# Whitening statistics moved to the tensor engine: column sums by matmul, the Gram matrix as two half-width matmuls, and the waits and scratch layout around them

A Trainium2 kernel in raw Bass, reviewed for correctness before it was run.

## The reference

~~~python
import numpy as np
import jax
import jax.numpy as jnp
def _softmax(x, axis=-1):
    return jax.nn.softmax(x, axis=axis)
def _gelu(x):
    return jax.nn.gelu(x, approximate=True)
def _silu(x):
    return jax.nn.silu(x)
def _sigmoid(x):
    return jax.nn.sigmoid(x)
def _layernorm(x, axis=-1, eps=1e-05):
    m = jnp.mean(x, axis=axis, keepdims=True)
    v = jnp.var(x, axis=axis, keepdims=True)
    return (x - m) / jnp.sqrt(v + eps)
def _scatter_add(tgt, idx, src, axis=0):
    return tgt.at[idx].add(src)
def _segment_sum(src, seg, n):
    return jax.ops.segment_sum(src, seg, n)
kernel_name = 'mk_conv_attn_hybrid_d2_conv_nhwc256_r4_900e4d'
def setup_inputs(seed: int=0):
    np.random.seed(seed)
    _w = jnp.asarray
    def _rec_inputs():
        import jax
        import jax.numpy as jnp
        _gk = jax.random.key(seed)
        x = -8.268e-05 + 0.9999 * jax.random.normal(jax.random.fold_in(_gk, 1), (16, 56, 56, 64), jnp.float32)
        return x
    x = _rec_inputs()
    def _L0_conv_setup():
        import jax, jax.numpy as jnp
        import numpy as np
        EPS = 1e-05
        M_PER_GROUP = 16
        ITER_NUM = 5
        def _iter_norm_whiten(x, gamma, beta):
            B, H, W, C = x.shape
            g = C // M_PER_GROUP
            m = M_PER_GROUP
            N = B * H * W
            xt = jnp.transpose(x, (3, 0, 1, 2)).reshape(C, N)
            mu = jnp.mean(xt, axis=1, keepdims=True)
            f = xt - mu
            fg = f.reshape(g, m, N)
            cov = jnp.einsum('gmn,gkn->gmk', fg, fg) / (jnp.float32(N) - 1.0)
            eye = jnp.eye(m, dtype=x.dtype)
            cov = (1.0 - EPS) * cov + EPS * eye
            trace = jnp.trace(cov, axis1=1, axis2=2)[:, None, None]
            sigma = cov / trace
            P = jnp.broadcast_to(eye, (g, m, m))
            for _ in range(ITER_NUM):
                P = (3.0 * P - P @ P @ P @ sigma) / 2.0
            wm = P / jnp.sqrt(trace)
            f_hat = jnp.einsum('gmk,gkn->gmn', wm, fg).reshape(C, B, H, W)
            out = jnp.transpose(f_hat, (1, 2, 3, 0))
            return gamma * out + beta
        key = jax.random.key(seed)
        k1, = jax.random.split(key, 1)
        x = jax.random.normal(k1, (16, 56, 56, 64), dtype=jnp.float32)
        gamma = jnp.ones((1, 1, 1, 64), dtype=jnp.float32)
        beta = jnp.zeros((1, 1, 1, 64), dtype=jnp.float32)
        return {'x': x, 'gamma': gamma, 'beta': beta}
    _L0_conv_all = _L0_conv_setup()
    _L0_conv_in = {k: v for k, v in _L0_conv_all.items() if k in ('gamma', 'beta')}
    del _L0_conv_all
    def _L1_attn_setup():
        import jax, jax.numpy as jnp
        import numpy as np
        WINDOW = 16
        EPS = 1e-05
        key = jax.random.key(seed)
        k1, = jax.random.split(key, 1)
        x = jax.random.normal(k1, (2, 4096, 64), dtype=jnp.float32)
        gamma = jnp.ones((64,), dtype=jnp.float32)
        beta = jnp.zeros((64,), dtype=jnp.float32)
        return {'x': x, 'gamma': gamma, 'beta': beta}
    _L1_attn_all = _L1_attn_setup()
    _L1_attn_in = {k: v for k, v in _L1_attn_all.items() if k in ('gamma', 'beta')}
    del _L1_attn_all
    def _L1_ffn_setup():
        import jax, jax.numpy as jnp
        import numpy as np
        NUM_EXPERTS = 8
        TOP_K = 2
        B, S, D = (8, 2048, 64)
        def _moe(tokens, router_w, w1, b1, w2, b2):
            N = tokens.shape[0]
            E = router_w.shape[0]
            logits = tokens.astype(jnp.float32) @ router_w.astype(jnp.float32).T
            probs = jax.nn.softmax(logits, axis=-1)
            rw, re = jax.lax.top_k(probs, TOP_K)
            if TOP_K > 1:
                rw = rw / jnp.maximum(rw.sum(-1, keepdims=True), 1e-12)
            rw = rw.astype(tokens.dtype)
            combine = jnp.zeros((N, E), tokens.dtype).at[jnp.arange(N)[:, None], re].set(rw)
            out = tokens
            for e in range(E):
                h = jax.nn.gelu(tokens @ w1[e] + b1[e], approximate=False)
                y = h @ w2[e] + b2[e]
                out = out + combine[:, e:e + 1] * y
            return out
        key = jax.random.key(seed)
        ks = jax.random.split(key, 4)
        scale = 1.0 / np.sqrt(D).astype(np.float32)
        return {'input_embeddings': jax.random.normal(ks[0], (B, S, D), jnp.float32), 'router_w': jax.random.normal(ks[1], (NUM_EXPERTS, D), jnp.float32) * scale, 'w1': jax.random.normal(ks[2], (NUM_EXPERTS, D, D), jnp.float32) * scale, 'b1': jnp.zeros((NUM_EXPERTS, D), jnp.float32), 'w2': jax.random.normal(ks[3], (NUM_EXPERTS, D, D), jnp.float32) * scale, 'b2': jnp.zeros((NUM_EXPERTS, D), jnp.float32)}
    _L1_ffn_all = _L1_ffn_setup()
    _L1_ffn_in = {k: v for k, v in _L1_ffn_all.items() if k in ('router_w', 'w1', 'b1', 'w2', 'b2')}
    del _L1_ffn_all
    return {'x': x, 'L0_conv_gamma': _L0_conv_in['gamma'], 'L0_conv_beta': _L0_conv_in['beta'], 'L1_attn_gamma': _L1_attn_in['gamma'], 'L1_attn_beta': _L1_attn_in['beta'], 'L1_ffn_router_w': _L1_ffn_in['router_w'], 'L1_ffn_w1': _L1_ffn_in['w1'], 'L1_ffn_b1': _L1_ffn_in['b1'], 'L1_ffn_w2': _L1_ffn_in['w2'], 'L1_ffn_b2': _L1_ffn_in['b2']}
def reference(x, L0_conv_gamma, L0_conv_beta, L1_attn_gamma, L1_attn_beta, L1_ffn_router_w, L1_ffn_w1, L1_ffn_b1, L1_ffn_w2, L1_ffn_b2):
    import jax
    import jax.numpy as jnp
    def _L0_conv_ref(x, gamma, beta):
        import jax, jax.numpy as jnp
        import numpy as np
        EPS = 1e-05
        M_PER_GROUP = 16
        ITER_NUM = 5
        def _iter_norm_whiten(x, gamma, beta):
            B, H, W, C = x.shape
            g = C // M_PER_GROUP
            m = M_PER_GROUP
            N = B * H * W
            xt = jnp.transpose(x, (3, 0, 1, 2)).reshape(C, N)
            mu = jnp.mean(xt, axis=1, keepdims=True)
            f = xt - mu
            fg = f.reshape(g, m, N)
            cov = jnp.einsum('gmn,gkn->gmk', fg, fg) / (jnp.float32(N) - 1.0)
            eye = jnp.eye(m, dtype=x.dtype)
            cov = (1.0 - EPS) * cov + EPS * eye
            trace = jnp.trace(cov, axis1=1, axis2=2)[:, None, None]
            sigma = cov / trace
            P = jnp.broadcast_to(eye, (g, m, m))
            for _ in range(ITER_NUM):
                P = (3.0 * P - P @ P @ P @ sigma) / 2.0
            wm = P / jnp.sqrt(trace)
            f_hat = jnp.einsum('gmk,gkn->gmn', wm, fg).reshape(C, B, H, W)
            out = jnp.transpose(f_hat, (1, 2, 3, 0))
            return gamma * out + beta
        return _iter_norm_whiten(x, gamma, beta)
    def _L1_attn_ref(x, gamma, beta):
        import jax, jax.numpy as jnp
        import numpy as np
        WINDOW = 16
        EPS = 1e-05
        B, N, D = x.shape
        w = WINDOW
        W = 2 * w + 1
        scale = D ** (-0.5)
        kv_pad = jnp.pad(x, ((0, 0), (w, w), (0, 0)))
        idx = jnp.arange(N)[:, None] + jnp.arange(W)[None, :]
        windows = kv_pad[:, idx]
        scores = jnp.einsum('bnd,bnwd->bnw', x, windows) * scale
        attn = jax.nn.softmax(scores, axis=-1)
        out = jnp.einsum('bnw,bnwd->bnd', attn, windows)
        mu = jnp.mean(out, axis=-1, keepdims=True)
        var = jnp.var(out, axis=-1, keepdims=True)
        out = (out - mu) * jax.lax.rsqrt(var + EPS) * gamma + beta
        return out
    def _L1_ffn_ref(input_embeddings, router_w, w1, b1, w2, b2):
        import jax, jax.numpy as jnp
        import numpy as np
        NUM_EXPERTS = 8
        TOP_K = 2
        B, S, D = (8, 2048, 64)
        def _moe(tokens, router_w, w1, b1, w2, b2):
            N = tokens.shape[0]
            E = router_w.shape[0]
            logits = tokens.astype(jnp.float32) @ router_w.astype(jnp.float32).T
            probs = jax.nn.softmax(logits, axis=-1)
            rw, re = jax.lax.top_k(probs, TOP_K)
            if TOP_K > 1:
                rw = rw / jnp.maximum(rw.sum(-1, keepdims=True), 1e-12)
            rw = rw.astype(tokens.dtype)
            combine = jnp.zeros((N, E), tokens.dtype).at[jnp.arange(N)[:, None], re].set(rw)
            out = tokens
            for e in range(E):
                h = jax.nn.gelu(tokens @ w1[e] + b1[e], approximate=False)
                y = h @ w2[e] + b2[e]
                out = out + combine[:, e:e + 1] * y
            return out
        b, s, d = input_embeddings.shape
        tokens = input_embeddings.reshape(b * s, d)
        return _moe(tokens, router_w, w1, b1, w2, b2).reshape(b, s, d)
    def _gn(v, G=32, eps=1e-05):
        B_, H_, W_, C_ = v.shape
        g = v.reshape(B_, H_, W_, G, C_ // G)
        m = jnp.mean(g, axis=(1, 2, 4), keepdims=True)
        s = jnp.var(g, axis=(1, 2, 4), keepdims=True)
        return ((g - m) / jnp.sqrt(s + eps)).reshape(v.shape)
    def _ln_c(v, eps=1e-06):
        m = jnp.mean(v, axis=-1, keepdims=True)
        s = jnp.var(v, axis=-1, keepdims=True)
        return (v - m) / jnp.sqrt(s + eps)
    def _ln_t(v, eps=1e-05):
        m = jnp.mean(v, axis=-1, keepdims=True)
        s = jnp.var(v, axis=-1, keepdims=True)
        return (v - m) / jnp.sqrt(s + eps)
    def _to_tokens(v):
        B_, H_, W_, C_ = v.shape
        return v.reshape(B_, H_ * W_, C_)
    def _from_tokens(t, like):
        return t.reshape(like.shape)
    x = _L0_conv_ref(x, L0_conv_gamma, L0_conv_beta)
    t = _to_tokens(x)
    t = t + _L1_attn_ref(_ln_t(t), L1_attn_gamma, L1_attn_beta)
    t = t + _L1_ffn_ref(_ln_t(t), L1_ffn_router_w, L1_ffn_w1, L1_ffn_b1, L1_ffn_w2, L1_ffn_b2)
    x = _from_tokens(t, x)
    return x
_drawn_inputs = setup_inputs
def setup_inputs(seed=0):
    import zlib
    import numpy as np
    out = dict(_drawn_inputs(seed))
    spreads = {'L0_conv_gamma': (1.0, 0.2),
     'L0_conv_beta': (0.0, 0.1),
     'L1_attn_gamma': (1.0, 0.2),
     'L1_attn_beta': (0.0, 0.1),
     'L1_ffn_b1': (0.0, 0.505),
     'L1_ffn_b2': (0.0, 0.322)}
    factors = {}
    for name, (base, spread) in spreads.items():
        noise = np.random.default_rng([zlib.crc32(name.encode()), seed]).standard_normal(out[name].shape)
        drawn = base * np.exp(spread * noise) if base else spread * noise
        out[name] = jnp.asarray(drawn.astype(out[name].dtype))
    for name, factor in factors.items():
        out[name] = (out[name] * factor).astype(out[name].dtype)
    return out
~~~

## The kernel before

This version passed the check below.

Parts that the change does not touch are left out, as marked.

~~~python
import concourse.bass as bass
from concourse import mybir
from contextlib import ExitStack
H = 2
BLK = 64
NB = 7
CH = NB * BLK
TAIL = (NB - 1) * BLK
MOVES = 2 * H
C = 64
WIN = 16
KEYS = BLK + 2 * WIN
E = 8
EM = E + 1
PARTS = 3
CP = 32
M_GROUP = 16
ITERS = 5
EPS_W = 1e-5
EPS_LN = 1e-5
SLOT2 = [0, 1, 0, 1, 0, 1, 2]
SLOT3 = [0, 1, 2, 0, 1, 2, 3]
NX = 4
ROUTE_STEPS = 19
ROUTE_FROM = 13
OUTSIDE = 16384.0
def hybrid_kernel(nc, x, g0, b0, g1, b1v, rw, w1, b1, w2, b2, k_eye, k_fold, k_group, k_block, k_band,
                  k_rank, k_sel, out):
    f32, bf16, f32r = mybir.dt.float32, mybir.dt.bfloat16, mybir.dt.float32r
    ALU, ACT, AX = mybir.AluOpType, mybir.ActivationFunctionType, mybir.AxisListType
    IMGS, HH, WW, _ = x.shape
    NP = IMGS // H
    TOK = HH * WW
    CPI = TOK // CH
    G = NP * CPI
    N = IMGS * TOK
    PTOK = H * TOK // 128
    assert CPI == 7 and G % 2 == 0 and NP >= NX and PTOK * 128 == H * TOK
    SCALE = float(C) ** -0.5
    CUT = 2 * C * (PTOK // 8)
    PIECES = [(0, CUT), (CUT, 2 * CUT), (2 * CUT, 3 * CUT), (3 * CUT, PTOK * C)]
    x_flat = x.rearrange("i a b c -> (i a b c)")
    x_pairs = x_flat.rearrange("(n p f) -> n p f", n=NP, p=128)
    x_tokens = x_flat.rearrange("(h g t c) -> g t h c", h=H, g=G, t=CH)
    out_tokens = out.rearrange("i a b c -> (i a b c)").rearrange("(h g t c) -> g t h c", h=H, g=G, t=CH)
    spill = nc.dram_tensor("tn_spill", (G, 128, CH), f32).ap()
    rows_xn = nc.dram_tensor("xn_rows", (NP, WIN + TOK + WIN, H, C), f32).ap()
    ctx = ExitStack()
    with ctx:
        def sb(name, shape, dt=f32):
            return ctx.enter_context(nc.sbuf_tensor(name, shape, dt))
        def pb(name, shape):
            return ctx.enter_context(nc.psum_tensor(name, shape, f32))
        def sem(name):
            return ctx.enter_context(nc.semaphore(name))
# ... lines 56 to 75 left out
        ARENA = 9016
        arena = sb("arena", [128, ARENA])
        def carve(at, shape, dt=f32, rows=128, base=arena, size=ARENA):
            n = 1
            for d in shape:
                n *= d
            cols = n if dt != bf16 else (n + 1) // 2
            assert at[0] + cols <= size, (at, n)
            view = base[0:rows, at[0]:at[0] + cols]
            at[0] += cols
            if dt != f32:
                view = view.bitcast(dt)
            if len(shape) == 2:
                view = view.rearrange("p (a b) -> p a b", a=shape[0])
            if len(shape) == 3:
                view = view.rearrange("p (a b c) -> p a b c", a=shape[0], b=shape[1])
            return view
        x1 = carve([0], [NX, PTOK * C], base=resid, size=G * CH)
        at = [4 * CH]
        colsum = carve(at, [NP, C])
        colsum2 = carve(at, [2, C])
        gram = carve(at, [C])
        srow = carve(at, [C])
        scol = carve(at, [1])
        outer = carve(at, [C])
        psig = carve(at, [2, C])
        pq = carve(at, [2, C])
        p15 = carve(at, [C])
        covd = carve(at, [C])
        small1 = carve(at, [16])
        rmat = carve(at, [C])
        sel_f = carve(at, [H * 4 * 128])
        w1_f = carve(at, [E * C])
        bias_f = carve(at, [H * C + C + 1])
        bias_p = carve(at, [PARTS, H * C + C + 2], bf16)
        wmean = carve(at, [4])
        fold = carve(at, [128])
        ones = carve(at, [128])
# ... lines 114 to 133 left out
        with nc.sbuf_tensor("yb", [128, CPI, NB, C + 1], f32) as yb:
# ... lines 135 to 140 left out
        prob = sb("prob", [KEYS, H, CH])
        sq = sb("sq", [128, 2, NB, C + 1])
        gated.append(sq[:, :, :, :].rearrange("p k b c -> p (k b c)")[:, 0:H * CH])
        t_s = sb("t_s", [128, 3, NB, C])
        tn_s = sb("tn_s", [128, 3, NB, C])
        tnt_s = sb("tnt_s", [128, 3, CH])
        st = sb("st", [128, NB, 6])
        sm = sb("sm", [128, 10, 3, NB])
        top = sb("top", [128, 5, NB * CPI])
        tn_rows = t_s[:, 0:2, :, :].rearrange("p k b c -> p k (b c)")
        p01 = pb("p01", [128, 2, 512])
        p2 = pb("p2", [128, 512])
        p34 = pb("p34", [128, 2, 512])
        p56 = pb("p56", [128, 2, 512])
        p7 = pb("p7", [128, 512])
        s_const, s_weights, s_x1 = sem("consts_in"), sem("weights_in"), [sem(f"x1_in{i}") for i in range(NX)]
        s_x1p = {n: [sem(f"x1_piece_in{n}_{i}") for i in range(3)] for n in (0, NP - 1)}
        s_zero, s_prep, s_prep_pool = sem("zeroed"), sem("prep_done"), sem("prep_pool")
        s_gram, s_colsum = sem("gram_done"), sem("colsum_done")
        s_cd, s_cp, s_ca = sem("chain_dve"), sem("chain_pe"), sem("chain_act")
        s_x2 = [sem(f"x2_in{i}") for i in range(7)]
        s_xt, s_xts, s_y, s_ys, s_yb = sem("xt"), sem("xt_copied"), sem("y"), sem("y_copied"), sem("yb")
        s_v, s_w, s_ln, s_r, s_n = sem("norm_steps"), sem("norm_var"), sem("norm_log"), sem("norm_rsqrt"), sem("norm_newton")
        s_red, s_xn = sem("pv_squares_summed"), sem("xn")
        s_xnt, s_kts = sem("xn_t"), sem("keys_copied")
        s_pad, s_xw, s_vd = sem("pads_zeroed"), sem("xn_rows_stored"), [sem(f"values_in{i}") for i in range(2)]
        s_s, s_p, s_o = sem("scores"), sem("probs"), sem("pv")
        s_sqy, s_sq, s_t = sem("y_squared"), sem("pv_squared"), sem("t_scaled")
        s_ws, s_wc, s_bc = sem("weight_sums"), sem("weights_centered"), sem("bias_centered")
        s_t2, s_tn, s_mr = sem("t2"), sem("tn"), sem("mean_scaled")
        s_tnt, s_tnts, s_l, s_ls = sem("tn_t"), sem("tn_t_copied"), sem("logits"), sem("logits_copied")
        s_sp = [sem(f"spilled{i}") for i in range(3)]
        s_top, s_gap, s_gexp, s_comb = sem("top_steps"), sem("top_gap"), sem("top_exp"), sem("combined")
        s_ti = [sem(f"tn_in{i}") for i in range(2)]
        s_tr = [sem(f"tn_rows_in{i}") for i in range(2)]
        s_hi, s_lo, s_cs, s_cpt = sem("tn_hi"), sem("tn_lo"), sem("comb_steps"), sem("comb_parts")
        s_ct, s_cts, s_ctd = sem("comb_t"), sem("comb_t_copied"), sem("comb_t_doubled")
        s_h, s_g, s_c, s_gm = sem("hidden"), sem("gelu"), sem("weights_spread"), sem("gated")
        s_l2, s_y3s, s_tt, s_fin = sem("second_layer"), sem("expert_sum_copied"), sem("back_t"), sem("fin")
        s_out = [sem(f"stored{i}") for i in range(2)]
        def wait(eng, s, n):
            if not isinstance(n, int) or n > 0:
                eng.wait_ge(s, n)
        def walk(eng, step, period, chunks, skew, after=lambda c: None):
            assert chunks % period == 0 and skew <= period
            for c in range(period):
                step(c, c, lambda d, c=c: d <= c)
# ... lines 188 to 190 left out
            for c in range(skew):
                step(chunks + c, c, lambda d, c=c: d > c)
                after(c)
        def pieces(tokens, g, tile):
            for h in range(H):
                yield (tile[:, 0:TAIL].rearrange("p (b h c) -> p b h c", b=NB // 2, h=H)[:, :, h],
                       tokens[g, 0:TAIL, h].rearrange("(b p) c -> p b c", p=128))
                yield tile[64 * h:64 * h + 64, TAIL:], tokens[g, TAIL:, h]
        def prv(c, d):
            return (c - d) % CPI
# ... lines 201 to 204 left out
        def sums(q):
            return (p7 if q % 2 == 0 else p56[:, 0])[:, 0:NB * (C + 1)]
        def norms(has):
            lo = 0 if has(0) else 1 if has(3) else 2
# ... lines 209 to 219 left out
        def route_at(g, slot):
            n = route_turn(g, slot)
            return (n // ROUTE_STEPS, n % ROUTE_STEPS - 1) if 0 <= n < NP * ROUTE_STEPS else (NP, None)
        LATE = 2
        blk = ctx.enter_context(nc.Block())
        @blk.sync
        def _(sp):
            def load(n):
                pieces = PIECES if n in s_x1p else [(0, PTOK * C)]
                for k, (lo, hi) in enumerate(pieces):
                    sp.dma_start(x1[:, n % NX, lo:hi], x_pairs[n][:, lo:hi])\
                      .then_inc(s_x1[n % NX] if k == len(pieces) - 1 else s_x1p[n][k], 16)
            for n in range(NX):
                load(n)
            for dst, src in ((eye[:, :], k_eye), (fold, k_fold), (group, k_group),
                             (block, k_block), (band[:, :], k_band),
                             (rank[:, :], k_rank.partition_broadcast(128)),
                             (gam0, g0.rearrange("a b c d -> (a b c d)").partition_broadcast(64)),
                             (bias_f[:, H * C:H * C + C], b0.rearrange("a b c d -> (a b c d)").partition_broadcast(128)),
                             (gam1[:, :], g1.partition_broadcast(128)),
                             (bet1[:, :], b1v.partition_broadcast(128))):
                sp.dma_start(dst, src).then_inc(s_const, 16)
            sp.wait_ge(s_zero, 1)
            for h in range(H):
                for p in range(PARTS):
                    r = CP * h + E * p
                    at_r = 64 * h + r + p
                    sp.dma_start(sel_f[at_r:at_r + E, :], k_sel[r:r + E, :]).then_inc(s_const, 16)
            for n in range(NX, NP):
                sp.wait_ge(s_gram, n + 1 - NX)
                sp.wait_ge(s_colsum, n + 1 - NX)
                load(n)
            def tokens_in2(g):
                wait(sp, s_xt, g - 2)
                for tile, tokens in pieces(x_tokens, g, x2[:, SLOT3[g % 7], :]):
                    sp.dma_start(tile, tokens).then_inc(s_x2[g % 7], 16)
            def rows_out(q):
                at_q = WIN + q % CPI * CH
                to = rows_xn[q // CPI, at_q:at_q + CH]
                sp.wait_ge(s_xn, q + 1)
                sp.dma_start(to[0:TAIL].rearrange("(b p) h c -> p b (h c)", p=128),
                             xn_s[:, 0:NB - 1, :].rearrange("p (b h) c -> p b (h c)", h=H)).then_inc(s_xw, 16)
                for h in range(H):
                    sp.dma_start(to[TAIL:, h], xn_s[64 * h:64 * h + 64, NB - 1, :]).then_inc(s_xw, 16)
            def values_in(q):
                at_q = q % CPI * CH
                sp.wait_ge(s_xw, 48 * min(q + 2, G))
                wait(sp, s_o, q - 1)
                for h in range(H):
                    sp.dma_start(values[q % 2][:, :, h, 0:C], windows(q // CPI, at_q, h)).then_inc(s_vd[q % 2], 16)
            for g in range(3):
                tokens_in2(g)
            sp.wait_ge(s_pad, 16 * 4)
            for g in range(G + 1):
                if g + 3 < G:
# ... lines 275 to 277 left out
                if g > 0:
                    values_in(g - 1)
            sp.wait_ge(s_xt, G)
            def rows(g, c):
                wait(sp, s_y3s, g - 1)
                sp.dma_start(tn_rows[:, c, :], spill[g]).then_inc(s_tr[c], 16)
            def step3(g, c, has):
                if has(0):
                    wait(sp, s_hi, g - 1)
                    wait(sp, s_lo, g - 1)
                    sp.dma_start(tn_in[:, c, :].rearrange("p (h n) -> p h n", h=H),
                                 spill[g].rearrange("(h p) n -> p h n", h=H)).then_inc(s_ti[c], 16)
                    if not isinstance(g, int):
                        rows(g, c)
                if has(2):
                    wait(sp, s_fin, g - 1)
                    for tile, tokens in pieces(out_tokens, g - 2, fin[:, c, :]):
                        sp.dma_start(tokens, tile).then_inc(s_out[c], 16)
            for c in range(2):
                sp.wait_ge(s_sp[c], 16)
                step3(c, c, lambda d: d == 0)
            for k in range(3):
                spilled = sum(1 for c in range(7) if SLOT2[c] == k) * NP
                sp.wait_ge(s_sp[k], 16 * spilled)
            sp.wait_ge(s_s, G)
            sp.wait_ge(s_t2, G)
            for c in range(2):
                rows(c, c)
            with sp.Fori(1, G // 2) as i:
                for c in range(2):
                    step3(i * 2 + c, c, lambda d: True)
            for c in range(2):
                step3(G + c, c, lambda d: d > 0)
            for c in range(2):
                sp.wait_ge(s_out[c], 16 * MOVES * (G // 2))
        @blk.gpsimd
        def _(pool):
            v = nc.gpsimd
            for dst, src in ((w1_f[0:64, :].rearrange("d (e f) -> d e f", e=E), w1.rearrange("e d f -> d e f")),
                             (w1_f[64:128, :].rearrange("d (e f) -> d e f", e=E), w1.rearrange("e d f -> d e f")),
                             (w2_s[:, :, :], w2.rearrange("(j e) f d -> (e f) j d", e=2)),
                             (b1_s[:, :], b1.rearrange("(j e) f -> (e f) j", e=2))):
                pool.dma_start(dst, src, allow_slow_non_contiguous=True).then_inc(s_weights, 16)
            v.memset(router[:, :, :], 0.0)
            v.memset(bias_f[:, 0:H * C], 0.0)
            v.memset(sel_f, 0.0)
            v.memset(bet0_rows[:, :], 0.0)
            v.memset(b2_p[:, :, :], 0.0)
            v.memset(ones_h[:, :], 1.0)
            v.memset(white[:, :, :], 0.0)
            v.memset(ones, 1.0)
            v.memset(v_a[:, :, :, C], 1.0)
            zeros = sq[0:WIN].rearrange("p k b c -> p (k b c)")[:, 0:NP // 2 * H * C]
            v.memset(zeros, 0.0).then_inc(s_zero, 1)
            pool.wait_ge(s_zero, 1)
            for half in range(2):
                for edge in (0, WIN + TOK):
                    pool.dma_start(rows_xn[half * (NP // 2):(half + 1) * (NP // 2), edge:edge + WIN].rearrange("n p h c -> p n (h c)"),
                                   zeros.rearrange("p (n c) -> p n c", n=NP // 2)).then_inc(s_pad, 16)
            for h in range(H):
                pool.dma_start(router[64 * h:64 * h + 64, h, :], rw.rearrange("e c -> c e"),
                               allow_slow_non_contiguous=True).then_inc(s_weights, 16)
                for d in range(2):
                    for p in range(PARTS):
                        r = H * CP * d + CP * h + EM * p
                        pool.dma_start(bias_f[r:r + E, C * h:C * h + C], b2).then_inc(s_weights, 16)
                        pool.dma_start(bias_f[r + E:r + EM, C * h:C * h + C], k_sel[0:1, 0:C]).then_inc(s_weights, 16)
            pool.wait_ge(s_weights, 16 * (4 + H * (1 + 4 * PARTS)))
            pool.wait_ge(s_const, 16 * 16)
            pool.wait_ge(s_bc, 3)
# ... lines 348 to 350 left out
            v.tensor_scalar(outside[:, :].rearrange("p (n q) -> p n q", q=BLK),
                            band[:, :].unsqueeze(1).to_broadcast([KEYS, 4 * H, BLK]), -1.0, OUTSIDE, ALU.add, ALU.mult)
            for p in range(PARTS):
                v.tensor_copy(bias_p[:, p, 0:H * C + C + 1], bias_f).then_inc(s_prep_pool, 1)
# ... lines 355 to 372 left out
            v.memset(keys_t[:, 0:WIN], 0.0)
            v.memset(keys_t[:, WIN + CPI * CH:], 0.0).then_inc(s_zero, 1)
            def step(g, c, has):
                if has(1):
                    q, cq = g - 1, prv(c, 1)
                    wait(pool, s_xn, g + 1 if has(0) else G)
                    ybc = yb[:, cq, :, 0:C]
                    v.tensor_tensor(ybc, ybc, bet1[:, :].unsqueeze(1).to_broadcast([128, NB, C]), ALU.add).then_inc(s_yb, 1)
                if has(3):
                    q, cq = g - 3, prv(c, 3)
# ... lines 383 to 387 left out
                    v.tensor_tensor(resid[:, bass.ds(q * CH, CH)].rearrange("p (b c) -> p b c", b=NB), t_s[:, sl],
                                    yb[:, cq, :, 0:C], ALU.add).then_inc(s_t2, 1)
            def after(c):
                if c == 2:
                    pool.wait_ge(s_s, G)
                    pool.wait_ge(s_o, G)
                    v.memset(ct_s, 0.0)
                    v.memset(cparts, 0.0).then_inc(s_zero, 1)
            walk(pool, step, 7, G, 4, after)
        @blk.scalar
        def _(act):
# ... lines 399 to 407 left out
            def step(g, c, has):
# ... lines 409 to 439 left out
                if has(5):
# ... lines 441 to 443 left out
                    if not isinstance(q, int) or q >= 2:
                        uses = sum(1 for k in range(prv(c, 5)) if SLOT2[k] == sl)
                        per = sum(1 for k in range(7) if SLOT2[k] == sl)
                        wait(act, s_sp[sl], 16 * (q // 7 * per + uses))
                    a.activation(tnt_s[:, sl, :], p56[:, 1, 0:CH], ACT.Copy).then_inc(s_tnts, 1)
                    wait(act, s_tnts, q + 1)
                    act.dma_start(spill[q], tnt_s[:, sl, :]).then_inc(s_sp[sl], 16)
# ... lines 451 to 454 left out
                if has(2):
                    q = g - 2
                    wait(act, s_s, q + 1)
                    a.activation(prob[:, :, :], p34[0:KEYS, :, 0:CH], ACT.Exp, scale=SCALE).then_inc(s_p, 1)
                lo, hi = norms(has)
                if lo < hi:
# ... lines 461 to 466 left out
            def gelu(g, c, j):
# ... lines 468 to 470 left out
                a.activation(hid[:, j % 2, :].rearrange("p (h n) -> p h n", h=H),
                             (p34 if j % 2 == 0 else p56)[:, :, 0:CH], ACT.Gelu, bias=b1_s[:, j:j + 1]).then_inc(s_g, 1)
            def double(g, c):
                wait(act, s_cts, g + 1)
# ... lines 475 to 486 left out
            def step3(g, c, has, i, first=0):
# ... lines 488 to 491 left out
                if has(0):
                    if not (isinstance(g, int) and g + 1 >= G):
                        high(g + 1, 1 - c, i + 1 + c)
                    gelu(g, c, 2)
                    gelu(g, c, 3)
                    share(G + 7 + g, 1)
                    if not (isinstance(g, int) and g + 1 >= G):
                        double(g + 1, 1 - c)
            for c in range(7):
# ... lines 501 to 505 left out
                if c == 4:
                    act.wait_ge(s_zero, 3)
                    double(0, 0)
                    share(G + 3, 1)
                    assert route_at(G + 3, 1) == (LATE, 11)
                if c == 5:
                    gelu(0, 0, 0)
            step3(0, 0, lambda d: d <= 0, 0, first=1)
            for g in range(1, G + 1):
                step3(g, g % 2, lambda d, g=g: d <= g < G + d, g // 2)
        @blk.vector
        def _(dve):
            v = nc.vector
            n_cd = [0]
            def link(ins):
                n_cd[0] += 1
                ins.then_inc(s_cd, 1)
                dve.wait_ge(s_cd, n_cd[0])
            for n in range(NP):
                if n in s_x1p:
                    for k in range(3):
                        dve.wait_ge(s_x1p[n][k], 16)
                dve.wait_ge(s_x1[n % NX], 16 * (n // NX + 1))
                v.tensor_reduce(colsum[:, n, :], x1[:, n % NX, :].rearrange("p (t c) -> p c t", c=C), AX.X, ALU.add).then_inc(s_colsum, 1)
            dve.wait_ge(s_colsum, NP)
            for k in range(2):
                last = v.tensor_reduce(colsum2[:, k, :], colsum.rearrange("p n c -> p c n"), AX.X, ALU.add)
            link(last)
            dve.wait_ge(s_const, 16 * 10)
            v.tensor_reduce(wmean[:, 2:3], bias_f[:, H * C:H * C + C], AX.X, ALU.add).then_inc(s_bc, 1)
            dve.wait_ge(s_bc, 1)
            v.tensor_scalar(bias_f[:, H * C + C:], wmean[:, 2:3], 1.0 / C, None, ALU.mult).then_inc(s_bc, 1)
            dve.wait_ge(s_bc, 2)
            v.tensor_scalar(bias_f[:, H * C:H * C + C], bias_f[:, H * C:H * C + C], bias_f[:, H * C + C:], None,
                            ALU.subtract).then_inc(s_bc, 1)
            dve.wait_ge(s_ws, 1)
            v.scalar_tensor_tensor(w1_f, p01[:, 0, 0:E * C], -0.5 / C, w1_f, ALU.mult, ALU.add).then_inc(s_wc, 1)
            for h in range(H):
                r = slice(64 * h, 64 * h + 64)
                v.scalar_tensor_tensor(router[r, h, :], p01[r, 1, h * E:(h + 1) * E], -1.0 / C, router[r, h, :],
                                       ALU.mult, ALU.add).then_inc(s_wc, 1)
            dve.wait_ge(s_ca, 1)
            v.tensor_tensor(w1_lo[:, :], w1_f, w1_hi[:, :].bitcast(f32), ALU.subtract)
            dve.wait_ge(s_gram, NP)
            v.tensor_copy(gram[0:64], p34[0:64, 0, 0:C])
            link(v.tensor_copy(gram[64:128], p34[64:128, 0, C:2 * C]))
            dve.wait_ge(s_cp, 1)
            v.tensor_copy(scol, p2[:, C:C + 1])
            link(v.tensor_copy(srow, p2[:, 0:C]))
            v.tensor_scalar(neg_mean[:, :], scol, -1.0 / N, None, ALU.mult)
            link(v.tensor_scalar(outer, srow, scol, -1.0 / N, ALU.mult, ALU.mult))
            link(v.tensor_tensor(outer, outer, p2[:, 2 * C:3 * C], ALU.add))
            link(v.tensor_tensor(outer, outer, block, ALU.mult))
            link(v.scalar_tensor_tensor(covd[0:64], eye[0:64, 0:64], EPS_W, outer[0:64], ALU.mult, ALU.add))
            link(v.tensor_tensor(p15[0:64], covd[0:64], eye[0:64, 0:64], ALU.mult))
            link(v.tensor_reduce(small1[0:64, 1:2], p15[0:64], AX.X, ALU.add))
            dve.wait_ge(s_cp, 2)
            link(v.tensor_copy(small1[0:64, 0:1], p7[0:64, 0:1]))
            link(v.reciprocal(small1[0:64, 2:3], small1[0:64, 0:1]))
            link(v.tensor_scalar(psig[0:64, 1, :], covd[0:64], small1[0:64, 2:3], None, ALU.mult))
            link(v.tensor_scalar(p15[0:64], eye[0:64, 0:64], 1.5, None, ALU.mult))
            link(v.scalar_tensor_tensor(psig[0:64, 0, :], psig[0:64, 1, :], -0.5, p15[0:64], ALU.mult, ALU.add))
            for it in range(ITERS - 1):
                dve.wait_ge(s_cp, 3 + 2 * it)
                v.tensor_scalar(p15[0:64], psig[0:64, 0, :], 1.5, None, ALU.mult)
                link(v.tensor_copy(pq[0:64].rearrange("p a b -> p (a b)"), p2[0:64, 0:2 * C]))
                dve.wait_ge(s_cp, 4 + 2 * it)
                link(v.scalar_tensor_tensor(psig[0:64, 0, :], p7[0:64, 0:C], -0.5, p15[0:64], ALU.mult, ALU.add))
            dve.wait_ge(s_ca, 3)
            link(v.tensor_tensor(small1[0:64, 5:6], small1[0:64, 0:1], small1[0:64, 4:5], ALU.mult))
            link(v.scalar_tensor_tensor(small1[0:64, 6:7], small1[0:64, 5:6], -0.5, small1[0:64, 4:5], ALU.mult, ALU.mult))
            link(v.scalar_tensor_tensor(small1[0:64, 7:8], small1[0:64, 6:7], 1.5, small1[0:64, 4:5], ALU.add, ALU.mult))
            link(v.tensor_scalar(rmat[0:64], psig[0:64, 0, :], small1[0:64, 7:8], None, ALU.mult))
            link(v.tensor_tensor(rmat[0:64], rmat[0:64], gam0, ALU.mult))
            dve.wait_ge(s_cp, 3 + 2 * (ITERS - 1))
            dve.wait_ge(s_zero, 1)
            link(v.tensor_reduce(wmean[:, 0:1], p2[:, 0:C], AX.X, ALU.add))
            link(v.tensor_scalar(wmean[:, 1:2], wmean[:, 0:1], 1.0 / C, None, ALU.mult))
            dve.wait_ge(s_prep_pool, 4 * PARTS - 1)
            for h in range(H):
# ... lines 586 to 589 left out
            T = NB * CPI
            def route(im, k):
# ... lines 592 to 603 left out
                if k in (0, 6):
                    ins = v.tensor_reduce(top[:, r, :], val, AX.X, ALU.max)
                if k in (1, 7):
                    ins = v.tensor_tensor(pick[:, r], val, over_e(top[:, r, :]), ALU.is_equal)
                if k in (2, 8):
                    ins = v.tensor_tensor(pick[:, r], pick[:, r], rank[:, :].unsqueeze(1).to_broadcast([128, T, E]), ALU.mult)
                if k in (3, 9):
                    ins = v.tensor_reduce(top[:, 4, :], pick[:, r], AX.X, ALU.max)
                if k in (4, 10):
                    ins = v.tensor_tensor(pick[:, r], pick[:, r], over_e(top[:, 4, :]), ALU.is_equal)
# ... lines 614 to 634 left out
                if k == 17:
                    v.tensor_tensor(weights_of(im),
                                    pick[:, 0], pick[:, 1], ALU.add).then_inc(s_comb, 1)
                    return
                ins.then_inc(s_top, 1)
            def step(g, c, has):
# ... lines 641 to 647 left out
                if has(0) or has(3):
                    of = slice(0 if has(0) else 1, 2 if has(3) else 1)
                    v.tensor_reduce(sm[:, 0, of, :], sq[:, of, :, 0:C], AX.X, ALU.add).then_inc(s_red, 1)
                    wait(dve, s_red, g + 1)
                if has(0):
# ... lines 653 to 655 left out
                if has(4):
# ... lines 657 to 663 left out
                    v.tensor_tensor(sm[:, 1, 2, :], st[:, :, 1], st[:, :, 4], ALU.subtract)
                    v.scalar_tensor_tensor(sm[:, 2, 2, :], st[:, :, 2], C * EPS_LN, st[:, :, 5], ALU.add, ALU.add).then_inc(s_v, 1)
                    wait(dve, s_v, (g - 4) * 3 + 2)
                    v.tensor_tensor(sm[:, 4, 2, :], sm[:, 1, 2, :], sm[:, 1, 2, :], ALU.mult).then_inc(s_v, 1)
# ... lines 668 to 674 left out
                if lo < hi:
# ... lines 676 to 679 left out
                    wait(dve, s_n, g * 3 + 2)
                    v.scalar_tensor_tensor(sm[:, 9, lo:hi, :], sm[:, 8, lo:hi, :], 1.5, sm[:, 7, lo:hi, :], ALU.add, ALU.mult).then_inc(s_n, 1)
                    wait(dve, s_n, g * 3 + 3)
                if has(0):
# ... lines 684 to 742 left out
            def step3(g, c, has, more=True):
# ... lines 744 to 759 left out
                if has(0):
# ... lines 761 to 764 left out
                    im, k = route_at(G + 7 + g, 1)
                    if im < NP:
                        route(im, k)
            def together(q, cq):
# ... lines 769 to 772 left out
                else:
                    wait(dve, s_tr[cq], 16 * (cur["fin"] + 1))
                v.tensor_tensor(y3, p2[:, 0:CH], tn_rows[:, cq, :], ALU.add).then_inc(s_y3s, 1)
            def finish(q, cq):
                wait(dve, s_tt, q + 1)
                stored(dve, q, cq)
                v.tensor_tensor(fin[:, cq, :], p7[:, 0:CH], resid[:, bass.ds(q * CH, CH)], ALU.add).then_inc(s_fin, 1)
            def stored(eng, q, cq):
                if isinstance(q, int):
# ... lines 782 to 784 left out
            for c in range(7):
# ... lines 786 to 788 left out
                if c == 3:
                    dve.wait_ge(s_zero, 3)
                    for k in range(5):
                        parts_step(0, 0, k)
# ... lines 793 to 797 left out
        def _(pe):
# ... lines 799 to 802 left out
                        last = t.matmul(dst[64 * h:64 * h + 64, b * width:(b + 1) * width], src[:, b * BLK:(b + 1) * BLK],
                                        weights[:, h * width:(h + 1) * width], start=True, stop=True)
                return last
            def to_paired(dst, src):
                for b in range(NB // 2):
                    t.transpose(dst[:, b * 128:(b + 1) * 128], src[:, b * 128:(b + 1) * 128], eye[:, :])
                return flip(dst, src, eye, blocks=[NB - 1])
            def from_paired(dst, src, weights, width, bias=None):
                alone = bias is None
                if not alone:
                    t.matmul(dst[:, 0:NB * width], ones_h[:, :], bias[:, :], start=True, stop=False)
                for b in range(NB // 2):
                    t.matmul(dst[:, b * 2 * width:(b + 1) * 2 * width], src[:, b * 128:(b + 1) * 128], weights,
                             start=alone, stop=alone)
                for h in range(H):
                    last = t.matmul(dst[64 * h:64 * h + 64, (NB - 1) * width:NB * width], src[:, (NB - 1) * BLK:CH],
                                    weights[:, h * width:(h + 1) * width], start=alone, stop=True)
                return last
            for m in range(NP // 2):
                if m == 2:
                    pe.wait_ge(s_weights, 16 * (4 + H * (1 + 4 * PARTS)))
                    pe.wait_ge(s_zero, 1)
                    t.matmul(p01[:, 0, 0:E * C], ones, w1_f, start=True, stop=True)
                    t.matmul(p01[:, 1, 0:H * E], ones, router[:, :, :].rearrange("p h e -> p (h e)"),
                             start=True, stop=True).then_inc(s_ws, 1)
                two = x1[:, 2 * m % NX:2 * m % NX + 2, :].rearrange("p a f -> p (a f)")
                for k in range(PTOK):
                    for n in range(2 * m, 2 * m + 2):
                        lo, hi = k * 2 * C - (n - 2 * m) * PTOK * C, (k + 1) * 2 * C - (n - 2 * m) * PTOK * C
                        for p in range(3):
                            if n in s_x1p and lo <= PIECES[p][0] < hi:
                                pe.wait_ge(s_x1p[n][p], 16)
                        if lo <= (PIECES[3][0] if n in s_x1p else 0) < hi:
                            pe.wait_ge(s_x1[n % NX], 16 * (n // NX + 1))
                    tile = two[:, k * 2 * C:(k + 1) * 2 * C]
                    last = t.matmul(p34[:, 0, 0:2 * C], tile, tile, start=(m == 0 and k == 0),
                                    stop=(m == NP // 2 - 1 and k == PTOK - 1))
                    if k in (PTOK // 2, PTOK - 1):
                        last.then_inc(s_gram, 1)
            pe.wait_ge(s_const, 16 * 16)
            pe.wait_ge(s_zero, 1)
            pe.wait_ge(s_cd, 2)
            t.matmul(p2[:, 0:C], ones, colsum2[:, 0, :], start=True, stop=True)
            t.matmul(p2[:, C:C + 1], colsum2.rearrange("p a b -> p (a b)"), ones[:, 0:1], start=True, stop=True)
            t.matmul(p2[:, 2 * C:3 * C], fold, gram, start=True, stop=True).then_inc(s_cp, 1)
            pe.wait_ge(s_x2[0], 16 * MOVES)
            to_paired(p01[:, 0], x2[:, 0, :]).then_inc(s_xt, 1)
            pe.wait_ge(s_cd, 9)
            t.matmul(p7[0:64, 0:1], group, small1[0:64, 1:2], start=True, stop=True).then_inc(s_cp, 1)
            for it in range(ITERS - 1):
                pe.wait_ge(s_cd, 14 + 2 * it)
                t.matmul(p2[0:64, 0:2 * C], psig[0:64, 0, :], psig[0:64].rearrange("p a b -> p (a b)"),
                         start=True, stop=True).then_inc(s_cp, 1)
                pe.wait_ge(s_cd, 15 + 2 * it)
                t.matmul(p7[0:64, 0:C], pq[0:64, 0, :], pq[0:64, 1, :], start=True, stop=True).then_inc(s_cp, 1)
            pe.wait_ge(s_cd, 14 + 2 * (ITERS - 1) + 5)
            t.matmul(p2[:, 0:C], fold[0:64, :], rmat[0:64], start=True, stop=True).then_inc(s_cp, 1)
            def step(g, c, has):
                if has(0) and not (isinstance(g, int) and g == 0):
                    pe.wait_ge(s_x2[c], 16 * MOVES * (g // 7 + 1))
                    wait(pe, s_xts, g)
# ... lines 864 to 872 left out
                if has(0):
                    if isinstance(g, int) and g == 0:
                        pe.wait_ge(s_prep, 1)
                    wait(pe, s_ys, g)
# ... lines 877 to 879 left out
                if has(3):
# ... lines 881 to 884 left out
                    for cell in range(NB):
                        for half in range(2):
                            b, h = (cell // 2 * 2 + half, cell % 2) if cell < NB - 1 else (cell, half)
                            last = t.matmul(sums(q)[64 * half:64 * half + 64, cell * (C + 1):(cell + 1) * (C + 1)],
                                            prob[:, h, b * BLK:(b + 1) * BLK], values[q % 2][:, b, h, :], start=True, stop=True)
                    last.then_inc(s_o, 1)
# ... lines 891 to 896 left out
                if has(5):
                    q, sl = g - 5, SLOT2[prv(c, 5)]
                    wait(pe, s_tn, q + 1)
                    wait(pe, s_tnts, q)
                    to_paired(p56[:, 1], tn_s[:, sl].rearrange("p b c -> p (b c)")).then_inc(s_tnt, 1)
                if has(2):
                    q, cq = g - 2, prv(c, 2)
                    wait(pe, s_kts, q + 2 if has(1) else q + 1)
                    wait(pe, s_p, q)
                    if g == 2:
                        pe.wait_ge(s_zero, 2)
                    for h in range(H):
                        t.matmul(p34[0:KEYS, h, 0:CH], eye_h[0:KEYS, 0:KEYS], outside[:, 0:CH], start=True, stop=False)
# ... lines 910 to 1002 left out
_INS = ['x', 'L0_conv_gamma', 'L0_conv_beta', 'L1_attn_gamma', 'L1_attn_beta', 'L1_ffn_router_w', 'L1_ffn_w1',
        'L1_ffn_b1', 'L1_ffn_w2', 'L1_ffn_b2']
def _constants(n_tokens):
# ... lines 1006 to 1009 left out
    block = np.tile(grp * f((1.0 - EPS_W) / (n_tokens - 1.0)), (2, 1))
# ... lines 1011 to 1017 left out
    return {"eye": np.eye(128, dtype=f), "fold": np.tile(eye64, (2, 2)), "group": grp, "block": block,
            "band": band, "rank": np.arange(E, 0, -1).astype(f), "sel": sel.reshape(128, -1)}
def kernel(**inputs):
# ... lines 1021 to 1029 left out
    for name, a in named.items():
        a = _np.ascontiguousarray(a)
        arrays[f"in_{name}_dram"] = a
        args.append(nc.dram_tensor(f"in_{name}_dram", a.shape, _mybir.dt.from_np(a.dtype), kind="ExternalInput").ap())
    args.append(nc.dram_tensor("out_0_dram", shape, _mybir.dt.float32, kind="ExternalOutput").ap())
# ... lines 1035 to 1038 left out
~~~

## The change

The whitening layer needs per-channel sums and a Gram matrix over all tokens. The change removes the eight large vector reductions over `x1` and forms the sums on the tensor engine, using a stationary `lanes` matrix of 1/32 and rotating the slices over four 32-partition strips of `p56[:, 0]`. The Gram matmul becomes two 64-column matmuls into the two halves of `p34`, so the unused cross blocks are no longer computed. Input slots are now released by `s_gram` alone, and the vector engine only folds the finished sums.

~~~diff
--- before.py
+++ after.py
@@ -91,9 +91,9 @@
                 view = view.rearrange("p (a b c) -> p a b c", a=shape[0], b=shape[1])
             return view
         x1 = carve([0], [NX, PTOK * C], base=resid, size=G * CH)
         at = [4 * CH]
-        colsum = carve(at, [NP, C])
+        lanes = carve(at, [32])
         colsum2 = carve(at, [2, C])
         gram = carve(at, [C])
         srow = carve(at, [C])
         scol = carve(at, [1])
@@ -155,9 +155,9 @@
         p7 = pb("p7", [128, 512])
         s_const, s_weights, s_x1 = sem("consts_in"), sem("weights_in"), [sem(f"x1_in{i}") for i in range(NX)]
         s_x1p = {n: [sem(f"x1_piece_in{n}_{i}") for i in range(3)] for n in (0, NP - 1)}
         s_zero, s_prep, s_prep_pool = sem("zeroed"), sem("prep_done"), sem("prep_pool")
-        s_gram, s_colsum = sem("gram_done"), sem("colsum_done")
+        s_gram = sem("gram_done")
         s_cd, s_cp, s_ca = sem("chain_dve"), sem("chain_pe"), sem("chain_act")
         s_x2 = [sem(f"x2_in{i}") for i in range(7)]
         s_xt, s_xts, s_y, s_ys, s_yb = sem("xt"), sem("xt_copied"), sem("y"), sem("y_copied"), sem("yb")
         s_v, s_w, s_ln, s_r, s_n = sem("norm_steps"), sem("norm_var"), sem("norm_log"), sem("norm_rsqrt"), sem("norm_newton")
@@ -246,9 +246,8 @@
                     at_r = 64 * h + r + p
                     sp.dma_start(sel_f[at_r:at_r + E, :], k_sel[r:r + E, :]).then_inc(s_const, 16)
             for n in range(NX, NP):
                 sp.wait_ge(s_gram, n + 1 - NX)
-                sp.wait_ge(s_colsum, n + 1 - NX)
                 load(n)
             def tokens_in2(g):
                 wait(sp, s_xt, g - 2)
                 for tile, tokens in pieces(x_tokens, g, x2[:, SLOT3[g % 7], :]):
@@ -325,8 +324,9 @@
             v.memset(b2_p[:, :, :], 0.0)
             v.memset(ones_h[:, :], 1.0)
             v.memset(white[:, :, :], 0.0)
             v.memset(ones, 1.0)
+            v.memset(lanes, 1.0 / 32)
             v.memset(v_a[:, :, :, C], 1.0)
             zeros = sq[0:WIN].rearrange("p k b c -> p (k b c)")[:, 0:NP // 2 * H * C]
             v.memset(zeros, 0.0).then_inc(s_zero, 1)
             pool.wait_ge(s_zero, 1)
@@ -520,18 +520,8 @@
             def link(ins):
                 n_cd[0] += 1
                 ins.then_inc(s_cd, 1)
                 dve.wait_ge(s_cd, n_cd[0])
-            for n in range(NP):
-                if n in s_x1p:
-                    for k in range(3):
-                        dve.wait_ge(s_x1p[n][k], 16)
-                dve.wait_ge(s_x1[n % NX], 16 * (n // NX + 1))
-                v.tensor_reduce(colsum[:, n, :], x1[:, n % NX, :].rearrange("p (t c) -> p c t", c=C), AX.X, ALU.add).then_inc(s_colsum, 1)
-            dve.wait_ge(s_colsum, NP)
-            for k in range(2):
-                last = v.tensor_reduce(colsum2[:, k, :], colsum.rearrange("p n c -> p c n"), AX.X, ALU.add)
-            link(last)
             dve.wait_ge(s_const, 16 * 10)
             v.tensor_reduce(wmean[:, 2:3], bias_f[:, H * C:H * C + C], AX.X, ALU.add).then_inc(s_bc, 1)
             dve.wait_ge(s_bc, 1)
             v.tensor_scalar(bias_f[:, H * C + C:], wmean[:, 2:3], 1.0 / C, None, ALU.mult).then_inc(s_bc, 1)
@@ -546,10 +536,12 @@
                                        ALU.mult, ALU.add).then_inc(s_wc, 1)
             dve.wait_ge(s_ca, 1)
             v.tensor_tensor(w1_lo[:, :], w1_f, w1_hi[:, :].bitcast(f32), ALU.subtract)
             dve.wait_ge(s_gram, NP)
-            v.tensor_copy(gram[0:64], p34[0:64, 0, 0:C])
-            link(v.tensor_copy(gram[64:128], p34[64:128, 0, C:2 * C]))
+            for k in range(2):
+                last = v.tensor_reduce(colsum2[:, k, :], p56[:, 0, 0:CH].rearrange("p (t c) -> p c t", c=C), AX.X, ALU.add)
+            link(last)
+            link(v.tensor_copy(gram, p34[:, 0, 0:C]))
             dve.wait_ge(s_cp, 1)
             v.tensor_copy(scol, p2[:, C:C + 1])
             link(v.tensor_copy(srow, p2[:, 0:C]))
             v.tensor_scalar(neg_mean[:, :], scol, -1.0 / N, None, ALU.mult)
@@ -817,8 +809,16 @@
                 for h in range(H):
                     last = t.matmul(dst[64 * h:64 * h + 64, (NB - 1) * width:NB * width], src[:, (NB - 1) * BLK:CH],
                                     weights[:, h * width:(h + 1) * width], start=alone, stop=True)
                 return last
+            SLICES = PTOK * C // CH
+            def column_sums(n):
+                for i in range(SLICES):
+                    k, r = (n * SLICES + i) % 4, (n * SLICES + i) // 4
+                    last = t.matmul(p56[32 * k:32 * k + 32, 0, 0:CH], lanes, x1[:, n % NX, i * CH:(i + 1) * CH],
+                                    start=(r == 0), stop=(r == NP * SLICES // 4 - 1))
+                last.then_inc(s_gram, 1)
+            pe.wait_ge(s_zero, 1)
             for m in range(NP // 2):
                 if m == 2:
                     pe.wait_ge(s_weights, 16 * (4 + H * (1 + 4 * PARTS)))
                     pe.wait_ge(s_zero, 1)
@@ -833,13 +833,14 @@
                             if n in s_x1p and lo <= PIECES[p][0] < hi:
                                 pe.wait_ge(s_x1p[n][p], 16)
                         if lo <= (PIECES[3][0] if n in s_x1p else 0) < hi:
                             pe.wait_ge(s_x1[n % NX], 16 * (n // NX + 1))
-                    tile = two[:, k * 2 * C:(k + 1) * 2 * C]
-                    last = t.matmul(p34[:, 0, 0:2 * C], tile, tile, start=(m == 0 and k == 0),
-                                    stop=(m == NP // 2 - 1 and k == PTOK - 1))
+                    for half in range(2):
+                        one = two[:, (2 * k + half) * C:(2 * k + half + 1) * C]
+                        t.matmul(p34[64 * half:64 * half + 64, 0, 0:C], one, one, start=(m == 0 and k == 0),
+                                 stop=(m == NP // 2 - 1 and k == PTOK - 1))
                     if k in (PTOK // 2, PTOK - 1):
-                        last.then_inc(s_gram, 1)
+                        column_sums(2 * m + (k > PTOK // 2))
             pe.wait_ge(s_const, 16 * 16)
             pe.wait_ge(s_zero, 1)
             pe.wait_ge(s_cd, 2)
             t.matmul(p2[:, 0:C], ones, colsum2[:, 0, :], start=True, stop=True)
~~~

## The check

The check is the build for the chip, then a run in the instruction-level simulator with its race detector on. The run must end, and the outputs must be finite and agree with the reference within bounds. The ways it can end:

A. it passes
B. a data race: two accesses to the same memory (SBUF, PSUM or DRAM) that nothing orders, a PSUM bank conflict among them
C. a semaphore race: a wait that different increments can meet, or an increment or clear that is not ordered with a wait and can change what the wait sees
D. deadlock or hang: instructions wait on each other for ever, whether the build finds the cycle, the simulator stops, or the run times out
E. NaN or inf turns up in an output or on the way
F. wrong values: finite, but they differ from the reference by more than the check allows
G. a read of memory that was never written or still holds another tile's data, or an access out of bounds
H. the build refuses the kernel: no space, an operand or instruction that the hardware rules do not allow, or a check of the builder such as low-precision accumulation
I. the chip stops the program with an error

## The review, before the run

**Arithmetic of the sums.** `x1` has 49·64 = 3136 columns per tile and `CH` is 448, so `SLICES` is exactly 7. Over 8 tiles that is 56 matmuls, 14 for each strip `k`. `start` falls on r = 0 and `stop` on r = 13, which matches `NP * SLICES // 4 - 1`. A slice holds seven whole tokens, so `"p (t c) -> p c t"` adds the right columns. Each strip holds its partial sum divided by 32 in 32 identical rows. The later `ones` matmul over 128 partitions restores the total, and 1/32 is exact.

**Gram.** The old code kept only the diagonal blocks of a 128-wide product. The new halves compute those two blocks, both in columns 0:C, and `link(v.tensor_copy(gram, p34[:, 0, 0:C]))` reads them there. `(2 * k + half) * C` runs over all 98 tokens of the pair.

**PSUM flags.** The Trainium skill's PSUM page says a first matmul clears bits per bank and written quadrant. The Gram halves own quadrants 0–1 and 2–3 of one bank, and both have a start at m = 0, k = 0. The four sum strips own one quadrant each of `p56[:, 0]`. No start clears another group, and all 128 rows are written before they are read.

**Slot reuse in `x1`.** `column_sums(2m)` runs at k = 24, after the last Gram read of tile 2m. `column_sums(2m+1)` runs at k = 48. The increment sits on the last of the seven sum matmuls, so `sp.wait_ge(s_gram, n + 1 - NX)` covers both kinds of read. For n = 0 the last piece (column 2304) is awaited at k = 18. For n = 7 it is awaited at k = 42. Both come before the sums of that tile.

**Counts.** `s_gram` still reaches 8. The `s_cd` chain still gives 1 for `colsum2` and 2 for `gram`, so `pe.wait_ge(s_cd, 2)` and all later numbers hold. That wait also keeps the later writes of `p56` and `p34` behind the vector reads.

**Deadlock.** PE waits for `s_zero`, and Pool has no wait before that increment. Load 4 needs `s_gram` 1, which PE produces from tiles 0 and 1. The early vector steps need `s_ws`, which PE issues at m = 2 without needing the vector engine. No cycle.

**Uninitialised `lanes`.** It is filled before the memset carrying `s_zero`, and `pe.wait_ge(s_zero, 1)` precedes the loop.

**Earlier vector start.** `dve.wait_ge(s_const, 16 * 10)` is now the first vector wait, while six more DMAs on that semaphore follow from the same queue. The partial wait was there before, but the long reductions perhaps hid it in time. It relies on the first ten copies completing first; the six others are issued later, behind `s_zero`.

**Scratch shift.** `lanes` takes 32 columns where `colsum` took 512, so every later prep view moves down by 480. The arena is shared with later buffers. Pool now also passes `s_bc` before the Gram is done. Its late `keys_t` memsets are safe only if the omitted lines wait for the end of preparation. First use of `keys_t` by the main walk depends on `s_prep`, which follows the whole chain.

**Least trust.** The strip at k = 3 writes `p56[96:128, 0, 0:CH]` with no explicit tile position. The TensorE page lists 96 as a legal output start and reports sixteen-tile packing, so the hardware rule is met. Whether the builder infers 96 on its own is not visible here. The arena shift is second.

Chances: A 66%, B 8%, C 4%, D 2%, E 1%, F 4%, G 3%, H 11%, I 1%.

Forecast: A

## The result

The version failed with a semaphore race.

~~~text
SemaphoreRace: DVE (I-3800) waits for semaphore $100 consts_in >= 160, which can be met by SP (I-59) (incremented it to 16), SP (I-60) (incremented it to 32), SP (I-61) (incremented it to 48), SP (I-62) (incremented it to 64), SP (I-63) (incremented it to 80), SP (I-64) (incremented it to 96), SP (I-65) (incremented it to 112), SP (I-66) (incremented it to 128), SP (I-67) (incremented it to 144), SP (I-68) (incremented it to 160) and also by SP (I-65) (incremented it to 112), SP (I-66) (incremented it to 128), SP (I-67) (incremented it to 144), SP (I-68) (incremented it to 160), SP (I-70) (incremented it to 176), SP (I-71) (incremented it to 192), SP (I-72) (incremented it to 208), SP (I-73) (incremented it to 224), SP (I-74) (incremented it to 240), SP (I-75) (incremented it to 256): on hardware the wait may pass after either.
~~~

## The repair

A later version passed the same check. Against the failing version:

~~~diff
--- before.py
+++ after.py
@@ -515,19 +515,19 @@
                 step3(g, g % 2, lambda d, g=g: d <= g < G + d, g // 2)
         @blk.vector
         def _(dve):
             v = nc.vector
             n_cd = [0]
             def link(ins):
                 n_cd[0] += 1
                 ins.then_inc(s_cd, 1)
                 dve.wait_ge(s_cd, n_cd[0])
-            dve.wait_ge(s_const, 16 * 10)
+            dve.wait_ge(s_const, 16 * 16)
             v.tensor_reduce(wmean[:, 2:3], bias_f[:, H * C:H * C + C], AX.X, ALU.add).then_inc(s_bc, 1)
             dve.wait_ge(s_bc, 1)
             v.tensor_scalar(bias_f[:, H * C + C:], wmean[:, 2:3], 1.0 / C, None, ALU.mult).then_inc(s_bc, 1)
             dve.wait_ge(s_bc, 2)
             v.tensor_scalar(bias_f[:, H * C:H * C + C], bias_f[:, H * C:H * C + C], bias_f[:, H * C + C:], None,
                             ALU.subtract).then_inc(s_bc, 1)
             dve.wait_ge(s_ws, 1)
             v.scalar_tensor_tensor(w1_f, p01[:, 0, 0:E * C], -0.5 / C, w1_f, ALU.mult, ALU.add).then_inc(s_wc, 1)
             for h in range(H):
~~~

## Why

**The fault.** The failing wait is `dve.wait_ge(s_const, 16 * 10)`, which the change leaves as the first instruction of the vector block. It asks for 160, but `s_const` receives 256 in all.

SP issues ten constant copies that each add 16. The tool lists them as I-59 to I-68. SP then runs `sp.wait_ge(s_zero, 1)` and issues H·PARTS = 2·3 = 6 copies into `sel_f` on the same semaphore. Those are I-70 to I-75.

Counted in whole increments, as the message lists them, a value of 160 means that some ten of sixteen copies have finished. It does not say which ten. On the chip a copy's 16 arrives in parts, so 160 can also be made up of parts of more than ten copies. The message gives two choices: the first ten, or I-65 to I-68 with the six `sel_f` copies (4 + 6 = 10).

No wait in the code rules the second choice out. The six wait only for `s_zero`. Pool raises it after its memsets and waits for nothing on `s_const` beforehand. Being issued later on the same queue does not make a copy finish later.

The "incremented it to" values rise in instruction order. By those values the increments came in order in the recorded run, and the report concerns what hardware may do instead.

**What is at stake.** Right after the wait, the vector engine reads `bias_f[:, H * C:H * C + C]`. That range is filled by the eighth of the ten copies, which is I-66 if they are numbered in issue order. The printed alternative happens to contain I-66, but by the same count a set of ten without it is possible.

The vector engine's shown reads of `eye`, `block` and `gam0` come after `dve.wait_ge(s_cp, 1)`. PE produces that only after `pe.wait_ge(s_const, 16 * 16)`, so those reads are covered. The bias read is the exposed one.

**What the change did.** The wait line itself is old. Earlier it stood behind eight `tensor_reduce` trips that waited for every `x1` load. Loads 4 to 7 are issued after the six `sel_f` copies in SP's code, so the vector engine reached this wait much later. Deleting that loop lets it reach the wait while all sixteen copies may be in flight.

No old wait in front of this line asked for the full count of `s_const`. Whether the waits for loads issued after the sixteen copies on the same queue gave that order, or only time, is not settled here. Why the checker accepted the older version is not shown.

**The repair.** It changes one line, to `dve.wait_ge(s_const, 16 * 16)`. The value 256 is the sum of all increments shown on `s_const`, so only one set of copies can meet it, and I-66 is in it. This cures the fault rather than silencing the check.

It adds no cycle. The six extra copies need `s_zero`, and Pool reaches that increment without the vector engine.

**What has nothing to do with it.** The repair leaves the sum matmuls, the four strips of `p56[:, 0]`, the two Gram halves, the `lanes` carve and the `s_gram` counts as they were, and the repaired version passed. The arena shift and the strip at partition 96 are thereby cleared for this check. What the longer wait costs in time is not shown.

## On a chip

Yes, it can do harm: the vector engine could sum and centre the bias columns of `bias_f` before their copy has landed, and wrong values would follow with no error. The Trainium skill's page "DMA: Bandwidth & Descriptors" states that completion is not first-in-first-out per issuing engine and that copies sharing a semaphore can fill each other's count. How often it would happen is not shown; no chip run was made.

## The review in hindsight

The review stood on the right line and closed it wrongly. It wrote: "It relies on the first ten copies completing first; the six others are issued later, behind `s_zero`." The first half names the condition that the wait rests on. The second half answers it with issue order, as though a later issue meant a later completion.

The code was enough to refute that. `v.memset(zeros, 0.0).then_inc(s_zero, 1)` follows only Pool memsets and DMA starts, with no wait on `s_const`. So `s_zero` says nothing about the ten copies. Counting 16 · 10 against a total of 16 · 16, with no wait between the two groups for the first to finish, gives more than one set that reaches 160.

The review also wrote that the deleted reductions perhaps "hid it in time". That was the cue to ask whether a semaphore ordered the two. It still gave C 4% and spent its distrust on the strip at partition 96 and the arena shift, which the repaired version left unchanged and passed with.

## What to carry to other kernels

When several DMAs share one semaphore, check whether each wait asks for the full total of everything that may have counted on it by then, or whether the copies it needs have a semaphore of their own and the wait asks for that semaphore's full total. A partial count does not name which copies landed, and issue order on one queue does not supply the missing order. When a change deletes work in front of a wait, check again every wait that now comes early, and ask which semaphore, not which delay, kept the other increments out.
